# A change to a kernel

A Trainium2 kernel in raw Bass. Each change is traced through the code before it is run; then its result is given, and at the end why.

## The inputs

From the reference program:

~~~python
kernel_name = 'mk_macaron_d2_jaxref_r8_2ab22f'
~~~

The reference program's inputs, by name, type and shape:

~~~text
L0_attn_x: float32 [8, 512, 128]
L0_attn_norm_in_g: float32 [128]
L0_attn_norm_in_b: float32 [128]
L0_attn_Wqkv: float32 [6, 384, 128]
L0_attn_bqkv: float32 [6, 384]
L0_attn_Wo: float32 [6, 128, 128]
L0_attn_bo: float32 [6, 128]
L0_attn_ln1_g: float32 [6, 128]
L0_attn_ln1_b: float32 [6, 128]
L0_attn_ln2_g: float32 [6, 128]
L0_attn_ln2_b: float32 [6, 128]
L0_attn_W1: float32 [6, 512, 128]
L0_attn_b1: float32 [6, 512]
L0_attn_W2: float32 [6, 128, 512]
L0_attn_b2: float32 [6, 128]
L0_ffn_gate_w: float32 [128, 8]
L0_ffn_w1: float32 [8, 128, 512]
L0_ffn_b1: float32 [8, 512]
L0_ffn_w2: float32 [8, 512, 128]
L0_ffn_b2: float32 [8, 128]
L1_attn_Wq: float32 [128, 128]
L1_attn_Wk: float32 [128, 128]
L1_attn_Wv: float32 [128, 128]
L1_attn_Wf1: float32 [128, 8]
L1_attn_Wf2: float32 [8, 128]
L1_attn_Wg: float32 [128, 16]
L1_attn_Wo1: float32 [128, 8]
L1_attn_Wo2: float32 [8, 128]
L1_attn_ln_w: float32 [128]
L1_attn_Wout: float32 [128, 128]
L1_ffn_ln1_g: float32 [128]
L1_ffn_ln1_b: float32 [128]
L1_ffn_ln2_g: float32 [128]
L1_ffn_ln2_b: float32 [128]
L1_ffn_Wq: float32 [128, 128]
L1_ffn_bq: float32 [128]
L1_ffn_Wk: float32 [128, 128]
L1_ffn_bk: float32 [128]
L1_ffn_Wv: float32 [128, 128]
L1_ffn_bv: float32 [128]
L1_ffn_Wo: float32 [128, 128]
L1_ffn_bo: float32 [128]
L1_ffn_Wr: float32 [128, 8]
L1_ffn_br: float32 [8]
L1_ffn_e_w1: float32 [8, 128, 512]
L1_ffn_e_b1: float32 [8, 512]
L1_ffn_e_w2: float32 [8, 512, 128]
L1_ffn_e_b2: float32 [8, 128]
~~~

## The kernel

This version passes the check below. Parts that the changes do not touch are left out, as marked.

~~~python
from contextlib import ExitStack
import numpy as np
import concourse.bass as bass
from concourse import mybir
F32 = mybir.dt.float32
BF16 = mybir.dt.bfloat16
I32 = mybir.dt.int32
U32 = mybir.dt.uint32
ALU = mybir.AluOpType
ACT = mybir.ActivationFunctionType
AX_X = mybir.AxisListType.X
P = 128
BATCHES, TOKENS = 8, 512
TPB = TOKENS // P
TILES = BATCHES * TPB
# ... lines 16 to 19 left out
EXPERTS = 8
# ... lines 21 to 23 left out
NO_SCORE = 3e38
# ... lines 25 to 29 left out
START = 1
# ... lines 31 to 40 left out
        self.eng, self.sem = eng, sem
    def add(self, ins):
        ins.then_inc(self.sem, 1)
        self.n += 1
# ... lines 45 to 76 left out
class AttentionPhase:
    def __init__(self, sem, tag, src):
        self.src = src
        both = (0, 1)
        self.scored = [ScoreItem(i, vs, KPAD, P * (i + 1)) for i, vs in
                       ((3, (0,)), (3, (1,)), (2, (0,)), (2, (1,)), (1, both), (0, both))]
        self.turned = [TurnedItem(j, vs, P * j, TOKENS - P * j) for j, vs in
# ... lines 84 to 110 left out
class LayerPipeline:
    STAGES, UNITS, ITEMS, LEAD, LAG, SLOTS = LAYERS * BATCHES, 2 * LAYERS * BATCHES, TPB, 5, 2, 3
    D_BANKS, A_BANKS, SUMS = (0, 1, 2, 3), (4, 5, 7), 6
    def __init__(self, sem):
        both = (0, 1)
        self.scored = [ScoreItem(0, both, 0, KPAD + P, True)] + \
            [ScoreItem(i, both, KPAD + P * (i - 1), 2 * P) for i in range(1, TPB)]
        self.turned = [TurnedItem(j, both, P * j, min(2 * P, TOKENS - P * j)) for j in range(TPB)]
# ... lines 119 to 130 left out
        for use in self.first_projections():
# ... lines 132 to 161 left out
        at, uses = (r, i, half), []
# ... lines 163 to 186 left out
    def d_bank(self, *use):
        return self.D_BANKS[self.D[use] % len(self.D_BANKS)]
    def a_bank(self, *use):
        return self.A_BANKS[self.A[use] % len(self.A_BANKS)]
    def values_at(self, u, i):
# ... lines 192 to 198 stand in the diff
        self.T_ev = sem(tag + "T_ev")
        self.up_done = sem(tag + "up_done")
# ... lines 201 to 212 stand in the diff
class RoutedPhase:
    RING = 8
    GROUPS = SLOTS // TPB
    MOVES = GROUPS // 2
    CONSTANTS = 7
    def __init__(self, sem):
# ... lines 219 to 227 left out
        self.T_ev = sem("s_T_ev")
# ... lines 229 to 234 left out
    def tile(self, use, j):
        return SLOTS * use + j
    def group(self, use, g):
        return self.GROUPS * use + g
# ... lines 239 to 250 left out
class RecurrencePhase:
    GROUPS, CHUNK, BANKS, BY_ACT = BATCHES, P, (4, 6), ("rows", "small", "f", "gate")
    QUERIES = TOKENS - SEEN
    def __init__(self, sem):
# ... lines 255 to 268 left out
        self.step = sem("r_step")
# ... lines 270 to 280 left out
        self.y_done = sem("r_y_done")
        self.x_done = sem("r_x_done")
        self.z_ev = sem("r_z_ev")
        self.use, self.consumed, counts = {}, [], [0, 0]
        for g in range(self.GROUPS):
# ... lines 286 to 304 left out
def build(nc, d, out):
    ctx = ExitStack()
    with ctx:
        def sb(name, shape, dt=F32):
            return ctx.enter_context(nc.sbuf_tensor(name, shape, dt))
        def sem(name):
            return ctx.enter_context(nc.semaphore(name))
        ps = ctx.enter_context(nc.psum_tensor("ps", [P, 8, 512], F32))
        X = sb("X", [P, TILES, P])
# ... lines 314 to 333 left out
        ident = sb("ident", [P, P])
        mask_win = sb("mask_win", [P, 2 * P], BF16)
        mask_win0 = sb("mask_win0", [P, KPAD + P], BF16)
        mask_cau = sb("mask_cau", [P, TOKENS], BF16)
# ... lines 338 to 348 left out
        zero = sb("zero", [P, P])
        ones = sb("ones", [P, P])
        rt = [sb(f"rt{i}", [P, TILES, EXPERTS]) for i in range(4)]
        C = sb("C", [P, TILES, EXPERTS])
# ... lines 353 to 363 left out
        at = [0]
        def take(*shape):
            n = int(np.prod(shape))
            v = arena[:, at[0]:at[0] + n]
            at[0] += n
            assert at[0] <= 34048
            if len(shape) == 2:
                v = v.rearrange("p (a b) -> p a b", b=shape[1])
            if len(shape) == 3:
                v = v.rearrange("p (a b c) -> p a b c", b=shape[1], c=shape[2])
            return v
        A = take(TILES, P)
        H = take(TILES, P)
        Q = [[take(2, TOKENS) for _ in range(2)] for _ in range(2)]
        K = [[take(KPAD + TOKENS) for _ in range(2)] for _ in range(2)]
        Vx = [take(TPB, HEADS * 32) for _ in range(2)]
        PT = [take(4 * 512) for _ in range(2)]
        On, ODs = [None, None], [None, None]
        On[0], ODs[0] = take(TPB, P), take(TOKENS)
        spare = at[0]
        On[1], ODs[1] = take(TPB, P), take(TOKENS)
        at[0] += 16
        Nm = [take(TPB, P) for _ in range(2)]
# ... lines 387 to 391 left out
        zT = [take(TPB * P) for _ in range(2)]
        hid = [take(512) for _ in range(2)]
        rows_at = at[0]
        zs = [take(TPB, P) for _ in range(2)]
        Cs = [take(TPB, EXPERTS) for _ in range(2)]
        cT = [take(TPB * P) for _ in range(2)]
# ... lines 398 to 400 left out
        at[0] = TILES * P
        aws, arows, fw1s, fw2s, frows, wqks = ([aw[:], take(4, P)], [arow[:], take(4, P)], [fw1[:], take(HID)],
                                               [fw2[:], take(CHUNKS, P)], [frow[:], take(3, P)], [wqk, take(4, P)])
        hids = hid + [take(512) for _ in range(2)]
        assert at[0] <= 2 * TILES * P
        at[0] = rows_at
        PTs = PT + [take(4 * 512)]
        at[0] = spare
        junk0 = take(8, KPAD + P)
        nbos, nb2s = ([sb(f"{n}{q}", [P, 1]) for q in range(2)] for n in ("nbo", "nb2"))
        at[0] = 2 * TILES * P
# ... lines 412 to 415 left out
        assert at[0] <= 2 * TILES * P + 2 * 2 * 2 * TOKENS + 2 * 2 * (KPAD + TOKENS)
        Y = w1.rearrange("p e (t k) -> p (e t) k", k=P)
        slot_of = C[:, 0:TPB, :].rearrange("p a b -> p (a b)").bitcast(U32)
        at[0] = 2 * TILES * P
        before = take(P)
# ... lines 421 to 430 left out
        at[0] = 0
        HT = take(TILES * P)
        KW = [take(CH, 2, HD) for _ in range(2)]
        assert at[0] == 2 * TILES * P
        HR = [z.rearrange("p (i k) -> p i k", k=P) for z in zT]
        at[0] = 2 * TILES * P
        UA = [take(CH, 2, HD) for _ in range(2)][::-1]
        KD, FD, VD = (take(HD, CH) for _ in range(3))
        QD = {2: take(HD, 3 * CH - (TOKENS - SEEN)), 3: take(HD, CH)}
        KT = take(CH, HD)
        FT, VT = ([take(CH, HD) for _ in range(2)] for _ in range(2))
        stk, stv, stq, stf = (take(TOKENS) for _ in range(4))
# ... lines 443 to 448 left out
        OQ = take(STEP_RING, HD, HD)
        GATE = take(BATCHES, OUT)
        assert at[0] <= rows_at - 2 * TPB * P - 2 * 512
        at[0] = rows_at
        zR, small = take(TOKENS), take(TOKENS)
# ... lines 454 to 459 stand in the diff
        at[0] = 0
        OF = take(BATCHES, SEEN)
        at[0] = 2 * TILES * P + 2 * CH * HD
        EX = take(BATCHES, TOKENS)
        assert at[0] <= 2 * TILES * P + 4 * CH * HD + 3 * HD * CH
        chunks = TOKENS // CH
# ... lines 466 to 485 left out
        moe = ExpertPhase(sem, "m_")
# ... lines 487 to 494 left out
        yb_done = sem("yb_done")
        yb_ev = sem("yb_ev")
# ... lines 497 to 500 left out
        def gate(eng):
            eng.sem_inc(sink, 1)
# ... lines 503 to 525 left out
        def _(sp):
# ... lines 527 to 547 left out
            def load_first_biases(a):
                with nc.allow_non_contiguous_dma(reason="small bias columns"):
# ... lines 550 to 554 left out
            load(X[:], d["x"].rearrange("b (i p) f -> p (b i) f", p=P))
# ... lines 556 to 563 left out
            sp.dma_start(xs.rearrange("(j p) f -> p j f", p=P), zero[:].unsqueeze(1).broadcast_to([P, SLOTS, P]))\
# ... lines 565 to 570 left out
            def routed_experts(use):
# ... lines 572 to 581 left out
                def results(k):
                    sp.wait_ge(S1.y_ev, S1.group(use, 2 * k + 2))
# ... lines 584 to 651 left out
            for g in range(R.GROUPS):
# ... lines 653 to 660 left out
            for b in range(BATCHES):
                sp.wait_ge(moe.acc_done, moe.result(1, b, EXPERTS - 1) + 2 + START)
                sp.dma_start(out.rearrange("b (i p) f -> p b i f", p=P)[:, b], X[:, TPB * b:TPB * (b + 1), :])\
# ... lines 664 to 666 left out
        def _(pool):
# ... lines 668 to 687 left out
            pool.memset(ident[:], 0.0).then_inc(const_ready, 1)
# ... lines 689 to 691 left out
            pool.memset(zero[:], 0.0).then_inc(const_ready, 1)
# ... lines 693 to 854 left out
            for s in (cau.od_ev, cau.shared_ev):
                pool.sem_inc(s, START)
            pool.sem_inc(cau.max_done, MAX_START)
            pool.sem_inc(cau.exp_done, EXP_START)
            pool.sem_inc(cau.pv_done, PV_START)
            for s in (moe.T_done, moe.T_ev, moe.gelu_done, moe.acc_done):
                pool.sem_inc(s, START)
            pool.sem_inc(yb_ev, START)
# ... lines 863 to 873 left out
            def recurrent_experts():
# ... lines 875 to 881 left out
                for c in range(R.GROUPS // 2):
# ... lines 883 to 886 left out
                    pool.sem_inc(R.rn_ready, 1)
# ... lines 888 to 890 left out
                pool.wait_ge(R.kt_ready, R.GROUPS // 2)
                pool.wait_ge(R.step, R.CHUNK * (R.GROUPS // 2 - 1) + 1)
# ... lines 893 to 910 left out
        def _(pe):
# ... lines 912 to 915 left out
            def layers():
# ... lines 917 to 951 left out
                def project_values(n):
                    bank = ring_a("v", n)
                    for i in range(TPB):
                        m = pe.matmul(ps[:, bank, i * P:(i + 1) * P], zT[0][:, i * P:(i + 1) * P],
                                      aws[n // BATCHES % 2][:, 2, :], start=(i == 0), stop=(i == TPB - 1),
                                      skip_group_check=True)
# ... lines 958 to 1014 left out
                def turned_score(m, k):
# ... lines 1016 to 1021 left out
                    for h in range(2):
                        lo, hi = 64 * h, min(64 * h + 192, t.w)
                        m = pe.matmul(out[64 * h:64 * h + 64, :, lo:hi], K[p][r][rows, t.k0 + lo:t.k0 + lo + 64],
                                      Q[p][r][rows, 0:2, t.q0 + lo:t.q0 + hi], start=True, stop=True,
                                      skip_group_check=True)
# ... lines 1027 to 1116 left out
            def attention(S, u0, m0):
                def bank7(use):
                    pe.wait_ge(S.shared_ev, use + START)
# ... lines 1120 to 1135 left out
                def project_values(p, use):
                    bank7(use)
                    for i in range(TPB):
                        m = pe.matmul(ps[:, 7, i * P:(i + 1) * P], zT[p][:, i * P:(i + 1) * P],
                                      aw[:, 2, :], start=(i == 0), stop=(i == TPB - 1),
                                      skip_group_check=True)
# ... lines 1142 to 1148 left out
                def sums_turned(b, r, use):
                    bank7(use)
                    pe.wait_ge(S.od_ev, S.unit(u0, b, r) + 1 + START)
                    for i in range(TPB):
                        m = pe.transpose(ps[:, 7, i * P:(i + 1) * P], ODs[r][:, i * P:(i + 1) * P], ident[:])
# ... lines 1154 to 1157 left out
                def project_out(use):
                    bank7(use)
                    for i in range(TPB):
                        m = pe.matmul(ps[:, 7, i * P:(i + 1) * P], OT[:, i, :], aw[:, 3, :],
                                      start=(i == 0), stop=(i == TPB - 1), skip_group_check=True)
# ... lines 1163 to 1182 left out
                def score(b, p, r, i, g, v):
# ... lines 1184 to 1188 left out
                    m = pe.matmul(ps[:, g, s.at(v):s.at(v) + s.kw], Q[p][r][rows, v, s.tile * P:(s.tile + 1) * P],
                                  K[p][r][rows, s.k0:s.k0 + s.kw], start=True, stop=True, skip_group_check=True)
                    if v == s.vs[-1]:
                        m.then_inc(S.s_done, 1)
                def turned_score(b, p, r, i, k):
# ... lines 1194 to 1198 left out
                    pe.matmul(ps[:, 4 + k % 2, 0:w].rearrange("p (v q) -> p v q", q=t.w),
                              K[p][r][rows, t.k0:t.k0 + P],
                              Q[p][r][rows, t.vs[0]:t.vs[-1] + 1, t.q0:t.q0 + t.w],
                              start=True, stop=True, skip_group_check=True).then_inc(S.t_done, 1)
# ... lines 1203 to 1214 left out
                def values(b, p, r, i):
                    t = S.turned[i]
                    pe.wait_ge(S.mask_done, S.item(u0, b, r, i) + 1)
                    if i == 0:
                        pe.wait_ge(S.od_ev, S.unit(u0, b, r) + START)
                    nv = len(t.vs)
                    for j, v in enumerate(t.vs):
                        for k, g in enumerate(T_ORDER):
                            at = 32 * (8 * r + 2 * g + v) - SLOT * v
                            m = pe.matmul(ps[32 * g:32 * g + 32, 6, t.q0:t.q0 + t.w], Vx[p][:, t.block, at:at + 32],
                                          PT[i % 2][:, (nv * k + j) * t.w:(nv * k + j + 1) * t.w],
                                          start=(i == 0 and j == 0),
                                          stop=True, skip_group_check=True)
                    m.then_inc(S.pv_done, 1)
                def stage(b, p, first=False, last=False):
                    for ph in range(2):
# ... lines 1231 to 1240 left out
                        for i in range(S.items):
                            if i == 0:
                                if ahead:
                                    pe.wait_ge(S.shared_ev, keys + 1 + START)
                                pe.wait_ge(S.shared_ev, max0 + 1 + START)
                            if i == 1:
                                pe.wait_ge(S.shared_ev, max1 + 1 + START)
# ... lines 1248 to 1262 left out
                for r in range(2):
                    if r == 0:
                        pe.wait_ge(S.shared_ev, use("zT") + 1 + START)
# ... lines 1266 to 1280 left out
                pe.wait_ge(S.shared_ev, use("wo") + 1 + START)
            def expert_pre(v0):
# ... lines 1283 to 1286 left out
                def logits(b):
                    pe.wait_ge(pT_ev, v0 + b + 1)
                    for t in range(TPB * b, TPB * (b + 1)):
                        m = pe.matmul(ps[:, 6, t * EXPERTS:(t + 1) * EXPERTS],
                                      rows(b)[:, t % TPB * P:(t % TPB + 1) * P], gate_w[:],
                                      start=(t == 0), stop=(t == TILES - 1), skip_group_check=True)
# ... lines 1293 to 1309 left out
            def routed_experts(use):
                def turn(g):
                    n = S1.group(use, g)
                    pe.wait_ge(S1.x_in[g // 2], 16 * (use + 1))
                    if n >= 2:
                        pe.wait_ge(S1.T_ev, n - 1)
                    turn_rows(5 + g % 2, XS[:, TPB * g:TPB * (g + 1), :], S1.T_done)
                def up(j):
                    n, g = S1.tile(use, j), j // TPB
                    pe.wait_ge(S1.T_ev, S1.group(use, g) + 1)
# ... lines 1320 to 1322 left out
                    for c in range(CHUNKS):
                        m = pe.matmul(ps[:, n % 3, c * P:(c + 1) * P], w1[:, j % S1.RING, c * P:(c + 1) * P],
                                      zT[g % 2][:, j % TPB * P:(j % TPB + 1) * P], start=(c == 0),
                                      stop=(c == CHUNKS - 1), skip_group_check=True)
                    m.then_inc(S1.up_done, 1)
                def down(j):
                    n, g, i = S1.tile(use, j), j // TPB, j % TPB
                    if i == 0 and S1.group(use, g) >= 2:
                        pe.wait_ge(S1.y_ev, S1.group(use, g) - 1)
                    pe.wait_ge(S1.gelu_done, n + 1)
                    y = ps[:, 3 + g % 2, i * P:(i + 1) * P]
                    for c in range(CHUNKS):
                        pe.matmul(y, hid[n % 2][:, c * P:(c + 1) * P], w2[:, j % S1.RING, c, :],
                                  start=(i == 0 and c == 0), stop=False, skip_group_check=True)
                    pe.matmul(y, owner[0:EXPERTS, j:j + 1].broadcast_to([EXPERTS, P]), eb2[:], start=False,
                              stop=True, skip_group_check=True).then_inc(S1.down_done, 1)
# ... lines 1339 to 1341 left out
                for j in range(SLOTS):
# ... lines 1343 to 1345 left out
                    if j % TPB == TPB - 1 and j // TPB + 2 < S1.GROUPS:
# ... lines 1347 to 1353 left out
            layers()
            barrier(pe, PH_LAYERS)
            expert_pre(BATCHES)
            barrier(pe, PH_MOE2)
            routed_experts(1)
            def dense(use):
# ... lines 1360 to 1376 stand in the diff
                    return HT.rearrange("p (b j t) -> p j b t", j=TPB, t=P)[:, g // 2, TPB * (g % 2):TPB * (g % 2 + 1)]
                def up(g, e, c):
                    pe.wait_ge(S.gelu_done, S.result(use, g, e) * CHUNKS + c + START)
                    out = ps[:, c % 2, :]
                    pe.matmul(out if use else out.rearrange("p (i t) -> p i t", t=P), E1(e)[:, c * P:(c + 1) * P],
                              rows(g), start=True, stop=True).then_inc(S.up_done, 1)
                def down(g, e, c):
                    pe.wait_ge(S.gelu_done, S.result(use, g, e) * CHUNKS + c + 2 + START)
                    if c == 0:
                        pe.wait_ge(S.acc_done, S.result(use, g, e) + START)
                    for i in range(TPB):
                        m = pe.matmul(ps[:, 2 + e % 2, i * P:(i + 1) * P], hid[c % 2][:, i * P:(i + 1) * P],
                                      E2(e)[:, c, :], start=(c == 0 and i == 0), stop=(c == CHUNKS - 1),
                                      skip_group_check=True)
                    if c == CHUNKS - 1:
                        m.then_inc(S.y_done, 1)
# ... lines 1393 to 1400 left out
                def project(g):
                    turned = bank(g, "rows")
                    pe.wait_ge(R.h_ready, g + 1)
                    for i in range(TPB):
                        m = pe.transpose(turned[:, i * P:(i + 1) * P], HR[g % 2][:, i, :], ident[:])
                    m.then_inc(R.p_done, 1)
                    first, n, _ = R.gated(g)
                    out = bank(g, "small")
                    consumed(g, "rows")
                    pe.matmul(out[0:8, :], fw1[:, 0:8], zR, start=True, stop=True, skip_group_check=True)
                    pe.matmul(out[32:32 + HEADS, :], fw1[:, 16:32], zR, start=True, stop=True, skip_group_check=True)
                    pe.matmul(out[64:72, 0:TPB * n].rearrange("p (i t) -> p i t", t=n), fw1[:, 8:16],
                              zR.rearrange("p (i t) -> p i t", i=TPB)[:, :, first::3], start=True, stop=True,
                              skip_group_check=True).then_inc(R.p_done, 1)
# ... lines 1415 to 1424 left out
                for g in range(S.GROUPS):
                    beside = use == 0 and g % 2
                    for s, (e, c) in enumerate(order):
# ... lines 1428 to 1431 left out
                            biases(g)
                        if s == 20 and g + 1 < S.GROUPS:
                            turn(g + 1)
                        if s == 15 and beside:
                            project(g - 1)
                        if s:
# ... lines 1438 to 1445 stand in the diff
            attention(cau, 0, 0)
            expert_pre(2 * BATCHES)
            dense(0)
            pe.wait_ge(R.w_ready, 1)
            pe.matmul(ps[:, 0, 0:P], ones[:], pos[:, 3, :], start=True, stop=True).then_inc(R.c_done, 1)
            barrier(pe, PH_REC)
            def gated_rows(b):
                if b >= 4:
                    pe.wait_ge(R.rows_var, b - 3)
                for i in range(TPB):
                    m = pe.transpose(ps[:, b % 4, i * P:(i + 1) * P], EX[:, b, i * P:(i + 1) * P], ident[:])
                m.then_inc(R.t_done, 1)
            def gated_out(b):
# ... lines 1459 to 1462 left out
                for i in range(TPB):
                    m = pe.matmul(ps[:, 4 + b % 4, i * P:(i + 1) * P], EX[:, b, i * P:(i + 1) * P], pos[:, 3, :],
                                  start=(i == 0), stop=(i == TPB - 1), skip_group_check=True)
                m.then_inc(R.y_done, 1)
# ... lines 1467 to 1477 left out
        def _(act):
            chain = Chain(act, a_chain)
            copy, exp, gelu, sigmoid = ACT.Copy, ACT.Exp, ACT.Gelu, ACT.Sigmoid
            act.sem_inc(moe.gelu_done, 1)
            def layers():
# ... lines 1483 to 1485 left out
                def rows_turned(n):
# ... lines 1487 to 1489 left out
                    act.activation(zT[0], bank, ACT.Identity, bias=nbos[n // BATCHES % 2][:]).then_inc(L.a_ev, 1)
                def queries(n, r):
                    bank = written("q", n, r)
                    for v in range(2):
                        m = act.activation(Q[n % 2][r][:, v, :], bank, ACT.Identity,
                                           bias=qbs[n // BATCHES % 2][:, r, v:v + 1], scale=hmv[:, v:v + 1])
                    m.then_inc(L.a_ev, 1)
                def keys(n, r):
                    bank = written("k", n, r)
                    k, bias = K[n % 2][r], colks[n // BATCHES % 2][:, r:r + 1]
                    if n % BATCHES < 2:
                        act.activation(k[:, 0:KPAD], zero[:, 0:KPAD], ACT.Identity, bias=bias)
                    act.activation(k[:, KPAD:], bank, ACT.Identity, bias=bias).then_inc(L.a_ev, 1)
                def values(n):
                    bank = written("v", n)
                    act.activation(Vx[n % 2].rearrange("p i (h k) -> p i h k", k=32)[:, :, :, 0:HD],
                                   bank.rearrange("p (i h k) -> p i h k", h=HEADS, k=HD), copy).then_inc(L.a_ev, 1)
                def heads_turned(s):
                    bank = written("oT", s)
                    act.activation(OT.rearrange("p a b -> p (a b)"), bank, ACT.Identity,
                                   bias=bvcs[s // BATCHES % 2][:]).then_inc(L.a_ev, 1)
                def ff_rows_turned(s):
                    bank = written("zT2", s)
                    act.wait_ge(L.rows_ready, 2 * (s // BATCHES) + 1)
                    act.activation(zT[1], bank, ACT.Identity, bias=nb2s[s // BATCHES % 2][:]).then_inc(L.a_ev, 1)
                def hidden(s, c):
                    bank = written("up", s, c)
                    act.activation(hids[c], bank, gelu, bias=fcols[s // BATCHES % 2][:, c:c + 1]).then_inc(L.a_ev, 1)
                def probs(m, k):
# ... lines 1519 to 1522 left out
                    act.activation(PTs[m % L.SLOTS][:, k * w:(k + 1) * w], bank[:, 0:w], exp, scale=-1.0)\
                        .then_inc(L.a_ev, 1)
                def pad_probs(u):
                    act.wait_ge(L.pad_ready, u + 1)
                    act.activation(pad_e[:, u // 2 % 2, u % 2, 0, :], pad_d[:, u % 2, :], exp, scale=-1.0)
                def sums(u):
# ... lines 1529 to 1531 left out
                    act.activation(ODs[0], ps[:, L.SUMS, :], copy).then_inc(L.od_ev, 1)
                def apply(kind, s):
                    act.wait_ge(L.rstd_ready, L.norm[kind, s] + 1)
                    for i in range(TPB):
                        t = TPB * (s % BATCHES) + i
                        m = act.activation(A[:, t, :], A[:, t, :], ACT.Identity, bias=r1[:, t:t + 1],
                                           scale=rstd[:, t:t + 1])
# ... lines 1539 to 1581 left out
            def attention(S, u0, m0):
                def written(use):
                    act.wait_ge(S.shared_done, use + 1)
                def rows_turned(p, use):
                    written(use)
                    act.activation(zT[p], ps[:, 7, :], copy).then_inc(S.shared_ev, 1)
                def queries(p, r, use):
                    written(use)
                    for v in range(2):
                        m = act.activation(Q[p][r][:, v, :], ps[:, 7, :], ACT.Identity, bias=qb[:, r, v:v + 1],
                                           scale=hmv[:, v:v + 1])
                    m.then_inc(S.shared_ev, 1)
                def keys(p, r, use):
                    written(use)
                    act.activation(K[p][r][:, KPAD:], ps[:, 7, :], ACT.Identity, bias=colk[:, r:r + 1])\
                        .then_inc(S.shared_ev, 1)
                def values(p, use):
                    written(use)
                    act.activation(Vx[p].rearrange("p i (h k) -> p i h k", k=32)[:, :, :, 0:HD],
                                   ps[:, 7, :].rearrange("p (i h k) -> p i h k", h=HEADS, k=HD), copy)\
                        .then_inc(S.shared_ev, 1)
                def heads_turned(use):
                    written(use)
                    act.activation(OT.rearrange("p a b -> p (a b)"), ps[:, 7, :], copy).then_inc(S.shared_ev, 1)
# ... lines 1606 to 1616 left out
                def probs(b, r, i, k):
# ... lines 1618 to 1623 left out
                    act.activation(PT[i % 2][:, k * w:(k + 1) * w], ps[:, 4 + k % 2, 0:w], exp, scale=-1.0)\
                        .then_inc(S.exp_done, 1)
                def sums(b, r):
                    act.wait_ge(S.pv_done, S.item(u0, b, r, S.items) + PV_START)
                    act.activation(ODs[r], ps[:, 6, :], copy).then_inc(S.od_ev, 1)
# ... lines 1629 to 1642 left out
                act.wait_ge(S.shared_ev, m0 + 1 + START)
# ... lines 1644 to 1654 left out
            def expert_pre(v0):
                for b in range(BATCHES):
                    act.wait_ge(pT_done, v0 + b + 1)
                    to = zT[b % 2] if v0 < 2 * BATCHES else HT[:, TPB * P * b:TPB * P * (b + 1)]
                    act.activation(to, ps[:, 5 + 2 * (b % 2), :], copy).then_inc(pT_ev, 1)
                act.wait_ge(d_ready, v0 // BATCHES + 1)
                act.activation(rt[1][:], rt[0][:], exp).then_inc(e_ready, 1)
            def routed_experts(use):
                def turned(g):
                    n = S1.group(use, g)
# ... lines 1665 to 1667 left out
                    act.activation(zT[g % 2], ps[:, 5 + g % 2, :], copy).then_inc(S1.T_ev, 1)
                def hidden(j):
# ... lines 1670 to 1673 left out
                    for c in range(CHUNKS):
                        at = slice(c * P, (c + 1) * P)
                        m = act.activation(hid[n % 2][:, at], ps[:, n % 3, at], gelu, bias=b1s[:, j, c:c + 1])
# ... lines 1677 to 1679 left out
                for j in range(SLOTS):
                    hidden(j)
                    if j % TPB == TPB - 1 and j // TPB + 2 < S1.GROUPS:
# ... lines 1683 to 1691 left out
            expert_pre(BATCHES)
            barrier(act, PH_MOE2)
            act.wait_ge(S1.routed, 2)
            routed_experts(1)
            def dense(use):
                S = moe
# ... lines 1698 to 1703 stand in the diff
                        n = TPB * g + i
                        m = act.activation(HR[g % 2][:, i, :], X[:, moe.tile(0, g, i), :], ACT.Identity,
                                           bias=r1[:, n:n + 1], scale=rstd[:, n:n + 1])
                    m.then_inc(R.h_ready, 1)
                def written(g, name):
                    act.wait_ge(R.p_done, R.use[g, name] + 1)
                    return ps[:, R.bank(g, name), :]
                def projected(g):
                    act.activation(zR, written(g, "rows"), copy).then_inc(R.pa_ev, 1)
# ... lines 1713 to 1716 left out
                    act.activation(small[0:8, :], low[0:8, :], copy)
                    act.activation(small[64:72, 0:TPB * n], low[64:72, 0:TPB * n], copy)
# ... lines 1719 to 1727 left out
                def by_time(c):
                    act.wait_ge(R.k_in, 128 * (c + 1))
                    if c:
                        act.wait_ge(R.pre_done, c)
                    if c >= 2:
                        act.wait_ge(R.step, R.CHUNK * (c - 1) + 1)
                    for dst, src in ((KT, KD), (FT[c % 2], FD), (VT[c % 2], VD)):
                        m = act.activation(dst, src.rearrange("p k t -> p t k"), copy)
                    m.then_inc(R.kt_ready, 1)
                if use == 0:
                    act.wait_ge(loaded, LAST_LOADED)
                for g in range(S.GROUPS):
                    beside = use == 0 and g % 2
                    for e in range(EXPERTS):
                        for c in range(CHUNKS):
                            act.wait_ge(S.up_done, S.result(use, g, e) * CHUNKS + c + 1)
                            act.activation(hid[c % 2], ps[:, c % 2, :], gelu, bias=B1(e)[:, c:c + 1])\
                                .then_inc(S.gelu_done, 1)
                            if (e, c) == (1, 3) and g == 0:
                                turn(g)
                            if (e, c) == (5, 0) and g + 1 < S.GROUPS:
                                turn(g + 1)
                            if (e, c) == (2, 3) and beside:
# ... lines 1751 to 1760 stand in the diff
            act.wait_ge(R.c_done, 1)
            act.activation(shift, ps[:, 0, 0:P], copy, scale=float(P)).then_inc(R.c_ready, 1)
            barrier(act, PH_REC)
            act.wait_ge(R.rows_rstd, 2)
            for b in range(2, BATCHES):
                act.wait_ge(R.y_done, b + 1)
                for i in range(TPB):
                    t = TPB * b + i
                    m = act.activation(A[:, t, :], ps[:, 4 + b % 4, i * P:(i + 1) * P], ACT.Identity,
                                       bias=zero[:, 0:1], scale=rstd[:, t:t + 1])
# ... lines 1771 to 1775 left out
        def _(dve):
            chain = Chain(dve, v_chain)
            norms = Tally()
            dve.sem_inc(moe.acc_done, 1)
# ... lines 1780 to 1804 left out
            def layers():
# ... lines 1806 to 1827 left out
                def maxima(m, g):
# ... lines 1829 to 1832 left out
                    for v in s.vs:
# ... lines 1834 to 1836 left out
                        x = dve.tensor_tensor_reduce(out=seen, in0=bank[:, s.at(v):s.at(v) + s.kw], in1=mask,
                                                     scale=1.0, scalar=NO_SCORE, op0=ALU.add, op1=ALU.min,
# ... lines 1839 to 1877 left out
                def shared(u, i, half):
                    for _, name, n, *r in L.shared(u, i, half):
# ... lines 1880 to 1894 left out
                for u in range(L.UNITS + 5):
# ... lines 1896 to 1904 left out
                    if r:
                        for _, name, n, *c in L.feed_forward(s):
# ... lines 1907 to 1910 left out
            def attention(S, u0, m0):
# ... lines 1912 to 1925 left out
                def project_out(b, use):
# ... lines 1927 to 1930 left out
                    dve.wait_ge(S.shared_ev, use + 1 + START)
# ... lines 1932 to 1958 left out
                def post_share(b):
                    chain.link(dve.scalar_tensor_tensor(out=tiles(X, b), in0=tiles(A, b), scalar=0.5,
                                                        in1=tiles(X, b), op0=ALU.mult, op1=ALU.add))
# ... lines 1962 to 1975 left out
                def maxima(b, r, i, g):
# ... lines 1977 to 1980 left out
                    for v in s.vs:
                        at = SLOT * (2 * g + v) + HD
                        m = dve.tensor_tensor_reduce(out=junk[:, g, s.at(v):s.at(v) + s.kw],
                                                     in0=ps[:, g, s.at(v):s.at(v) + s.kw], in1=mask,
                                                     scale=1.0, scalar=NO_SCORE, op0=ALU.add, op1=ALU.min,
# ... lines 1986 to 2013 left out
                for step in posts.values():
                    step(b)
# ... lines 2016 to 2056 left out
            def routed_experts(use):
                for g in range(S1.GROUPS):
# ... lines 2059 to 2061 left out
            def entry_stats(b):
                norm_stats(lambda t: X[:, TPB * b + t, :], TPB, TPB * b, E.var_ready)
            def summed(use, b):
                dve.wait_ge(S1.g_in[b], 16 * TPB * (use + 1))
                for t in range(TPB * b, TPB * (b + 1)):
                    chain.add(dve.scalar_tensor_tensor(out=X[:, t, :], in0=Y[:, t, :], scalar=r1[:, t:t + 1],
                                                       in1=X[:, t, :], op0=ALU.mult, op1=ALU.add))
                chain.join()
                entry_stats(b)
            def centred(b):
                if b < 2:
                    dve.wait_ge(R.x_done, b + 1)
                else:
                    dve.wait_ge(R.z_ev, b - 1)
                    chain.link(dve.tensor_tensor(tiles(X, b), tiles(A, b), tiles(X, b), ALU.add))
                for t in range(TPB * b, TPB * (b + 1)):
                    chain.add(dve.scalar_tensor_tensor(out=X[:, t, :], in0=shift, scalar=r1[:, t:t + 1],
                                                       in1=X[:, t, :], op0=ALU.mult, op1=ALU.add))
                chain.join()
                entry_stats(b)
            def scaled(dst, b, by):
                for t in range(TPB * b, TPB * (b + 1)):
                    chain.add(dve.tensor_scalar(dst[:, t, :], X[:, t, :], mv[:, t, 0:1], by[:, t:t + 1],
                                                ALU.subtract, ALU.mult))
            def normed(use, b):
                dve.wait_ge(E.rstd_ready, E.roots(use, b))
                if use:
                    scaled(A, b, rstd)
                dst, g, shift = (H, arow[:, 2, :], row(arow[:, 3, :])) if use else (A, crow[:, 0, :], pos[:])
                scaled(dst, b, r2)
# ... lines 2092 to 2109 left out
            def expert_pre(v0, first):
                use = v0 // BATCHES
                top1 = use < 2
                if top1:
                    if not first:
                        chain.link(dve.tensor_tensor(X[:], X[:], A, ALU.add))
                    norm_stats(lambda t: X[:, t, :], TILES)
                    norm_wait()
                    for b in range(BATCHES):
                        t0 = TPB * b
                        norm_apply(lambda t: H[:, t0 + t, :], lambda t: X[:, t0 + t, :], TPB, t0)
# ... lines 2121 to 2156 left out
                dve.tensor_tensor(C[:], rt[3][:], wide(r1), ALU.mult).then_inc(moe.c_ready, 1)
# ... lines 2158 to 2176 left out
            def add(use, g, e):
                S, n = moe, moe.result(use, g, e)
                if (g, e) == (0, 0):
                    dve.wait_ge(S.c_ready, use + 1)
                dve.wait_ge(S.y_done, n + 1)
                dve.wait_ge(S.acc_done, n + 1 + START)
                for i in range(TPB):
                    t = S.tile(use, g, i)
                    m = dve.scalar_tensor_tensor(
                        out=X[:, t, :], in0=ps[:, 2 + e % 2, i * P:(i + 1) * P],
# ... lines 2187 to 2199 stand in the diff
                    dve.wait_ge(S.acc_done, (g + 1) * EXPERTS + 1 + START)
                    norm_stats(lambda i: X[:, moe.tile(0, g, i), :], TPB, TPB * g, R.var_ready)
                def silu(g):
                    n = R.stored(g) - len(R.names(g)) + len(R.BY_ACT)
                    for name, to in (("k", stk), ("v", stv), ("q", stq)):
                        if name in R.names(g):
# ... lines 2206 to 2226 left out
                    chain.link(dve.tensor_reduce(C1, KT, AX_X, ALU.add))
                    chain.link(dve.tensor_tensor(KT, av, wide(C1), ALU.mult))
                    chain.link(dve.tensor_tensor(ua, ua, KT, ALU.add))
                    dve.engine_nop().then_inc(R.pre_done, 1)
                def beside(c, at):
# ... lines 2232 to 2252 stand in the diff
                    return dve.tensor_tensor(KV[:, t % 2], VT[q][:, at].unsqueeze(2).broadcast_to([P, HD, HD]),
                                             KW[q][:, at, 0, :].unsqueeze(1).broadcast_to([P, HD, HD]), ALU.mult)
                for e in range(EXPERTS):
                    add(0, 0, e)
                stats_of(0)
                for e in range(EXPERTS):
# ... lines 2259 to 2264 left out
                dve.memset(SH[:, STEP_RING - 1], 0.0).then_inc(R.step, 1)
                for t in range(TOKENS):
# ... lines 2267 to 2273 left out
                    dve.wait_ge(R.step, t + 1)
# ... lines 2275 to 2294 left out
                    dve.tensor_reduce(new.rearrange("p v k -> p (v k)"), MJ, AX_X, ALU.add).then_inc(R.step, 1)
                    if t >= R.QUERIES and j == STEP_RING - 1:
# ... lines 2297 to 2301 left out
                        dve.wait_ge(R.step, t + 2)
# ... lines 2303 to 2306 left out
                    beside(c, at)
# ... lines 2308 to 2319 left out
            for b in range(2):
                dve.wait_ge(R.rows_rstd, 1)
                dve.wait_ge(R.y_done, b + 1)
                for i in range(TPB):
                    t = TPB * b + i
                    m = dve.scalar_tensor_tensor(out=X[:, t, :], in0=ps[:, 4 + b % 4, i * P:(i + 1) * P],
                                                 scalar=rstd[:, t:t + 1], in1=X[:, t, :], op0=ALU.mult, op1=ALU.add)
# ... lines 2327 to 2330 left out
            for g in range(moe.GROUPS):
                for e in range(EXPERTS):
                    add(1, g, e)
def newton(eng, chain, y, w, t):
    chain.link(eng.tensor_scalar(y.bitcast(I32), w.bitcast(I32), -0.5, MAGIC, ALU.mult, ALU.add))
    for _ in range(3):
# ... lines 2337 to 2340 left out
def _lay_out(x):
# ... lines 2342 to 2366 left out
    where = np.arange(TOKENS, dtype=np.float32)[:, None]
# ... lines 2368 to 2373 left out
def kernel(**inputs):
# ... lines 2375 to 2380 left out
    out = nc.dram_tensor("out_0_dram", (BATCHES, TOKENS, P), F32, kind="ExternalOutput").ap()
# ... lines 2382 to 2384 left out
~~~

## The check

Each version is built for the chip and then run in the instruction-level simulator with its race detector on. The run must end, and the outputs must be finite and agree with the reference within bounds. A version can fail by a data race, a semaphore race, a deadlock, NaN or inf, wrong values, a read of memory that it has not written, or a refusal by the build. The simulator fills memory that was never written with NaN and refuses most reads of bytes that still belong to an earlier tile.

## Change 1, to the kernel above

~~~diff
--- before.py
+++ after.py
@@ -192,7 +192,7 @@
         m = self.ITEMS * u + i - self.LAG
         return m if 0 <= m < self.ITEMS * self.UNITS else None
 class ExpertPhase:
-    GROUPS = BATCHES
+    GROUPS, FIRST_SCALED = BATCHES, 2
     def __init__(self, sem, tag):
         self.c_ready = sem(tag + "c_ready")
         self.T_done = sem(tag + "T_done")
@@ -201,12 +201,17 @@
         self.gelu_done = sem(tag + "gelu_done")
         self.y_done = sem(tag + "y_done")
         self.acc_done = sem(tag + "acc_done")
+        self.add_done = sem(tag + "add_done")
     def tile(self, use, g, i):
         return TPB * g + i if use else TPB * (TPB * (g % 2) + i) + g // 2
     def step(self, use):
         return 1 if use else TPB
     def group(self, use, g):
         return self.GROUPS * use + g
+    def scaled(self, use, g):
+        return use == 0 and g >= self.FIRST_SCALED
+    def addition(self, g, e):
+        return (g - self.FIRST_SCALED) * EXPERTS + e
     def result(self, use, g, e):
         return self.group(use, g) * EXPERTS + e
 SLOTS = TILES + EXPERTS
@@ -454,6 +459,7 @@
         shift = zR[:, 0:P]
         at[0] = junk_at
         OD = take(HD, SEEN)
+        scaled = [take(TOKENS) for _ in range(2)]
         N2, RN, T1 = (frow[:, k, :] for k in range(3))
         C1 = fw1[:, 32:32 + CH]
         G1 = [fw2[:, 2 + q, :] for q in range(2)]
@@ -1360,17 +1366,28 @@
                 S = moe
                 order = [(e, c) for e in range(EXPERTS) for c in range(CHUNKS)]
                 def turn(g):
-                    pe.wait_ge(yb_ev, S.group(use, g) + START)
+                    pe.wait_ge(S.T_ev, S.group(use, g) + START)
                     pe.wait_ge(S.c_ready, use + 1)
                     for i in range(TPB):
-                        m = pe.transpose(ps[0:EXPERTS, 7, i * P:(i + 1) * P], C[:, S.tile(use, g, i), :], ident[:])
+                        m = pe.transpose(ps[0:EXPERTS, 5, i * P:(i + 1) * P], C[:, S.tile(use, g, i), :], ident[:])
                     m.then_inc(S.T_done, 1)
                 def biases(g):
                     pe.wait_ge(S.T_ev, S.group(use, g) + 1 + START)
+                    pe.wait_ge(yb_ev, S.group(use, g) + START)
+                    alone = not S.scaled(use, g)
                     for i in range(TPB):
                         m = pe.matmul(ps[:, 7, i * P:(i + 1) * P], cT[g % 2][0:EXPERTS, i * P:(i + 1) * P], eb2[:],
-                                      start=(i == 0), stop=(i == TPB - 1), skip_group_check=True)
-                    m.then_inc(yb_done, 1)
+                                      start=(i == 0), stop=alone and i == TPB - 1, skip_group_check=True)
+                    if alone:
+                        m.then_inc(yb_done, 1)
+                def add(g, e):
+                    pe.wait_ge(S.acc_done, S.result(use, g, e) + 2 + START)
+                    m = pe.matmul(ps[:, 7, :], ident[:], scaled[e % 2], start=False, stop=e == EXPERTS - 1,
+                                  skip_group_check=True)
+                    m.then_inc(S.add_done, 1)
+                    if e == EXPERTS - 1:
+                        pe.wait_ge(S.add_done, S.addition(g, e) + 1)
+                        pe.sem_inc(yb_done, 1)
                 def rows(g):
                     if use:
                         return HT[:, TPB * P * g:TPB * P * (g + 1)]
@@ -1438,8 +1455,16 @@
                             down(g, *order[s - 1])
                         elif g and (use or beside):
                             down(g - 1, *order[-1])
+                        if c == 3 and e and s > 9 and S.scaled(use, g):
+                            if e == 2:
+                                add(g, 0)
+                            add(g, e - 1)
+                        if s == 5 and beside and S.scaled(use, g - 1):
+                            add(g - 1, EXPERTS - 1)
                     if beside:
                         down(g, *order[-1])
+                        if S.scaled(use, g):
+                            add(g, EXPERTS - 1)
                         project(g)
                 if use:
                     down(S.GROUPS - 1, *order[-1])
@@ -1698,6 +1723,16 @@
                 def turn(g):
                     act.wait_ge(S.T_done, S.group(use, g) + 1 + START)
                     act.activation(cT[g % 2][0:EXPERTS, :], ps[0:EXPERTS, 7, :], copy).then_inc(S.T_ev, 1)
+                def scale(g, e):
+                    n = S.result(use, g, e)
+                    act.wait_ge(S.y_done, n + 1)
+                    if S.addition(g, e) >= 2:
+                        act.wait_ge(S.add_done, S.addition(g, e) - 1)
+                    for i in range(TPB):
+                        m = act.activation(scaled[e % 2][:, i * P:(i + 1) * P], ps[:, 2 + e % 2, i * P:(i + 1) * P],
+                                           ACT.Identity, bias=zero[:, 0:1],
+                                           scale=C[:, S.tile(use, g, i), e:e + 1])
+                    m.then_inc(S.acc_done, 1)
                 def normed(g):
                     act.wait_ge(R.rstd_ready, g + 1)
                     for i in range(TPB):
@@ -1751,10 +1786,19 @@
                                 normed(g - 1)
                             if (e, c) == (3, 3) and beside:
                                 projected(g - 1)
+                            if (e, c) == (1, 3) and use == 0 and g in (4, 6):
+                                by_time(g // 2 - 1)
+                            if c == 1 and e and S.scaled(use, g):
+                                scale(g, e - 1)
+                            if (e, c) == (0, 3) and beside and S.scaled(use, g - 1):
+                                scale(g - 1, EXPERTS - 1)
                     if beside:
+                        if S.scaled(use, g):
+                            scale(g, EXPERTS - 1)
                         normed(g)
                         projected(g)
-                        by_time(g // 2)
+                        if g in (1, S.GROUPS - 1):
+                            by_time(g // 2)
             attention(cau, 0, 0)
             expert_pre(2 * BATCHES)
             dense(0)
@@ -2187,13 +2231,15 @@
                         scalar=C[:, t, e:e + 1], in1=X[:, t, :], op0=ALU.mult, op1=ALU.add)
                 m.then_inc(S.acc_done, 1)
                 if e == 3:
-                    n = S.group(use, g)
-                    dve.wait_ge(yb_done, n + 1)
-                    dve.wait_ge(S.acc_done, n * EXPERTS + e + 2 + START)
-                    x = X[:, S.tile(use, g, 0):S.tile(use, g, TPB - 1) + 1:S.step(use), :]
-                    dve.tensor_tensor(x, ps[:, 7, :].rearrange("p (i k) -> p i k", k=P), x, ALU.add)\
-                        .then_inc(yb_ev, 1)
-                    dve.wait_ge(yb_ev, n + 1 + START)
+                    dve.wait_ge(S.acc_done, n + 2 + START)
+                    add_bank(use, g)
+            def add_bank(use, g):
+                S, n = moe, moe.group(use, g)
+                dve.wait_ge(yb_done, n + 1)
+                x = X[:, S.tile(use, g, 0):S.tile(use, g, TPB - 1) + 1:S.step(use), :]
+                dve.tensor_tensor(x, ps[:, 7, :].rearrange("p (i k) -> p i k", k=P), x, ALU.add)\
+                    .then_inc(yb_ev, 1)
+                dve.wait_ge(yb_ev, n + 1 + START)
             def recurrent_experts():
                 S, last = moe, R.CHUNK - 1
                 def stats_of(g):
@@ -2232,21 +2278,17 @@
                     g = 2 * c + 2
                     if g >= R.GROUPS:
                         return
-                    if at % 5 == 4 and at < 40:
-                        add(0, g, at // 5)
-                    if at == 40:
+                    if at == 36:
+                        add_bank(0, g)
                         stats_of(g)
-                    if at in (44, 49, 54):
-                        add(0, g + 1, (at - 44) // 5)
-                    if at == 58:
+                    if at == 60:
                         silu(g)
-                    if at in (61, 66, 71, 76, 81):
-                        add(0, g + 1, 3 + (at - 61) // 5)
-                    if at == 82:
+                    if at == 86:
+                        add_bank(0, g + 1)
                         stats_of(g + 1)
-                    if at == 102:
+                    if at == 106:
                         silu(g + 1)
-                    if at == 121:
+                    if at == 123:
                         lengths(c + 1)
                 def outer(t):
                     q, at = t // R.CHUNK % 2, t % R.CHUNK
~~~

### Trace

1. The diff, hunk by hunk.
 - `ExpertPhase` gains `FIRST_SCALED`, semaphore `add_done`, and helpers `scaled` and `addition`.
 - An SBUF pair `scaled` of 512 floats each is taken after `OD`.
 - PE `turn`: waits on `T_ev` instead of `yb_ev`, and transposes into bank 5 instead of 7.
 - PE `biases`: gains the `yb_ev` wait, and for scaled groups keeps bank 7 open.
 - PE `add`: new identity matmul into bank 7; it increments `add_done` and finally `yb_done`.
 - The PE loop places those adds.
 - ACT `scale`: new, from banks 2/3 to `scaled`; it increments `acc_done`.
 - The ACT loop places `scale` and moves `by_time`.
 - DVE: `add_bank` is split out, and the recurrence schedule loses its per-expert adds.

2. Counts of `acc_done`. It starts at 2 (`pool.sem_inc(s, START)` and `dve.sem_inc(moe.acc_done, 1)`). DVE increments it for use 0 groups 0 and 1 (results 0 to 15), ACT for results 16 to 63, and DVE again in use 1. Could ACT's increment 16 overtake DVE's 15? `down` for result 16 waits for 17, which is only 15 increments, so `y_done` alone does not exclude it. ACT, however, runs `normed(1)` at the end of group 1. That waits `rstd_ready >= 2`, and `stats_of(1)` comes after `acc_done >= 2*8+1+START` = 18, all 16 additions. ACT is FIFO, so `scale(2, 0)` follows. Closed.

3. PE `add(2, 0)` waits `acc_done >= 16+2+1` = 19, meaning 17 increments, with result 16 included. `add(2, 1)` waits for 20. Both are placed at s = 11 (e=2, c=3). ACT issues `scale(2, 0)` at (1,1) and `scale(2, 1)` at (2,1), each needing only `y_done` of downs that PE issued by s = 8. No cycle there. At the end of an even group, `scale(2, 7)` sits at group 3's (0,3) and `add(2, 7)` at s = 5; its `down` is issued at s = 0. For an odd group, both are placed after the loop. Closed.

4. Reuse of `scaled[e % 2]`. `addition` runs 0 to 47. `scale` number a waits `add_done >= a-1`, so addition a-2 has finished reading that slot. The two operands of the matmul are `ident` and `scaled`, both fp32 in SBUF with 512 output columns in one bank, which is legal. `scale` writes all 512 columns before the increment. What else lies at `junk_at` is left out, so overlap there cannot be judged.

5. Accumulation in bank 7. `biases` uses `start=True` only on its first matmul, at i = 0; the other three quarters find their bits clear and overwrite, as the Trainium skill's PSUM page states. The later `start=False` adds then accumulate over all 512 columns. The next bank clear is `biases(g+1)`, which now waits `yb_ev >= group+START`, hence after `add_bank(g)` read it. For e = 7, `add` waits `add_done` and only then does `pe.sem_inc(yb_done, 1)`, so completion precedes the signal. Closed.

6. The bank of the weight transposes. PE now has
 `m = pe.transpose(ps[0:EXPERTS, 5, i * P:(i + 1) * P], C[:, S.tile(use, g, i), :], ident[:])`.
 Is bank 5 free? `expert_pre` used banks 5 and 7, and its `logits` waited on `pT_ev`; `turn` waits on `c_ready`, which follows. `R.BANKS` is (4, 6). Free in use 0.
 Who reads bank 5? The ACT `turn` stands as context in the diff, unchanged:
 `act.activation(cT[g % 2][0:EXPERTS, :], ps[0:EXPERTS, 7, :], copy).then_inc(S.T_ev, 1)`.
 It still reads bank 7. No printed line in `dense` copies bank 5. So `cT` is not filled with the transposed weights.

7. What ACT gets, group by group. Group 0, use 0: bank 7 last held `expert_pre`'s odd batch, since `ps[:, 5 + 2 * (b % 2), :]` for b = 7 is bank 7. Rows 0 to 7 are finite transposed activations. Group 1: PE issues `turn(1)` at s = 20 and ACT reads at (5,0). Bank 7 then holds group 0's bias product. Group 3: bank 7 holds group 2's partial expert sum. In each case the bytes are written and finite, so neither NaN nor unwritten data follows. `biases(g)` then computes `cT.T @ eb2` from these and `add_bank` puts the product into `X`. This holds on every schedule. `eb2`'s values are not printed; only an all-zero `eb2` would hide it.

8. Does the wrong read also race with a PE write? `turn(g)`'s T_done follows earlier PE writes in order, and the Trainium skill's tensor-engine page says matmuls complete in program order. The next bank 7 write, `biases(g)`, waits for `T_ev`. For scaled group 2, `add(2, 3)` is at s = 19, before `turn(3)`; `add(2, 4)` at s = 23 waits for `scale(2, 4)`, which ACT issues at (5,1), after the read at (5,0). So no unordered write meets it.

9. Reads against reads: PE `turn(1)` no longer waits on `yb_ev`, so ACT's bank 7 read for group 1 is not ordered with DVE's `add_bank(use, 0)` read. The PSUM page says that two engines reading one bank and quadrant together collide on the chip. No bytes are written by either side, and the overlap depends on timing. This is possible, not certain; use 1 has the same pair.

10. `cT[g % 2]` reuse: `turn(2)` on PE follows `biases(0)` in PE order, and ACT waits for its `T_done`. PE's own `T_ev >= group+START` covers the preceding group's read in count: 1, 2, 3. Nothing hangs.

11. The moved `by_time`. Chunk 0 runs at g = 1, chunk 1 at g = 4 (1,3), chunk 2 at g = 6, chunk 3 at g = 7. `by_time(1)` needs `k_in` from `silu(3)` at step 106, which follows `add_bank(0, 3)` at 86. Of DVE, PE group 4's `biases` needs only that `yb_ev`. `lengths(1)` is at 123, after `silu(3)`. No cycle in the printed lines. In `add`, e == 3, `n` is now the result index, so `acc_done >= n+2+START` equals the old value.

12. Weighing. The certain fault is step 6: writer in bank 5, reader in bank 7, with synchronisation intact, which yields finite wrong bias terms in every group of both uses. The read-read bank overlap of step 9 comes second. The forecast is that the run ends, with outputs that differ from the reference.

Verdict before the run: it gives wrong values (chance of passing: 4 in 100).

### Result

The version failed with a data race.

~~~text
PsumBankConflict: PSUM bank conflict (core 0): Activation READ(ps) and the earlier DVE READ(ps) both use PSUM bank 7, partitions 0-31, and nothing orders them: the earlier instruction is DVE instruction #9789 and engine Activation is only synchronized with DVE instructions through #9784.
Prior Instruction I-62063 : DVE TensorTensor wait:S[yb_done]>=1 out=[dt.float32@X_set:[[4096, 128], [512, 4], [1, 128]]] in=[dt.float32@ps_set+3584:[[4096, 128], [1, 512]], dt.float32@X_set:[[4096, 128], [512, 4], [1, 128]]] op=AluOpType.add  update:S[yb_ev]++1
Current Instruction I-49793 : ACT Activation wait:S[m_T_done]>=3 out=[dt.float32@arena_set+30808:[[34048, 8], [1, 512]]] in=[dt.float32@ps_set+3584:[[4096, 8], [1, 512]], 0, 1, 0] func=ActivationFunctionType.Copy  update:S[m_T_ev]++1
~~~

## Trying a fix

Steps 6 and 9 found this. ACT I-49793, `S[m_T_done]>=3`, is `turn(1)` copying bank 7; DVE I-62063, `S[yb_done]>=1`, is `add_bank` for group 0. The transposes moved to bank 5, so the reader must move there too.

~~~diff
--- before.py
+++ after.py
@@ -1723,5 +1723,5 @@
                 def turn(g):
                     act.wait_ge(S.T_done, S.group(use, g) + 1 + START)
-                    act.activation(cT[g % 2][0:EXPERTS, :], ps[0:EXPERTS, 7, :], copy).then_inc(S.T_ev, 1)
+                    act.activation(cT[g % 2][0:EXPERTS, :], ps[0:EXPERTS, 5, :], copy).then_inc(S.T_ev, 1)
                 def scale(g, e):
                     n = S.result(use, g, e)
~~~

ACT then leaves bank 7 to PE and DVE, and `cT` receives the transposed weights. Each PE `turn` waits for the preceding copy through `T_ev`, so bank 5 is safe to rewrite. No semaphore count changes. The remaining risk lies in what the early stop hid: the arena range of `scaled` after `OD`, and the left-out condition that places `biases`. The printed counts of `acc_done`, `add_done` and `by_time` hold, so a pass is likely. Chance of passing: 82 in 100.

The patched version passed the check.

The run confirms that with ACT reading bank 5 no race or deadlock is reported and the outputs agree with the reference, though the patched version was not run on a chip. The patch cures the fault, adds no wait and gives up no part of the change. The check ran to its end, so the arena range of `scaled` and the placing of `biases`, which rest on left-out lines, raised no failure.

## Why change 1 failed

The deciding rule, which the check's message and the Trainium skill's PSUM page share, is that accesses of different engines to one bank and quadrant must be ordered, reads included. Before the change PE's `turn(1)` waited for `yb_ev >= 2`, so DVE's read had finished before `T_done`, and hence before ACT's read. The wait that moved to `biases` orders PE's next write of bank 7, not this read.

A chip would be harmed. That page gives an overlap of ACT and DVE reads as an error with wrong data, and even without overlap `cT` would hold wrong bytes.

The trace in hindsight. Step 9 found the reported pair but weighed it wrongly: "the overlap depends on timing. This is possible, not certain". Only a collision on a chip depends on timing; the check asks whether something orders the two reads, and no printed wait does. The conflict was therefore certain to be flagged once met, and it is met before outputs are compared.

Step 12 then ranked it second and said "synchronisation intact", which contradicts step 9. The bank mismatch of steps 6 and 7 is real and has the same source line, but the run stopped at the conflict, so it never came to wrong values. Step 8 tested only PE writes against the ACT read, which is sound as far as it goes. The recounts in steps 2, 3, 8 and 11 hold. The patched version has neither the mismatch nor this pair, in either use.

To carry over. When a wait moves from a producer to a later instruction while a PSUM buffer changes bank, check every reader's bank and which engine pairs the old wait ordered. Two unordered reads of one bank and quadrant by different engines count as a certain failure of this check, whatever their timing.
